# Gated selective-scan image block with convolution, permuted rows and residual

A Trainium2 kernel in raw Bass, and a series of changes to it. Each change is traced through the code, then its result is given.

The sixteen images run as PH = 8 phases of NB = 2 images, and each engine (SP, Pool, ACT, DVE, PE) has its own instruction stream with a cycle function that overlaps the scan of phase i with the projection and convolution of phase i + 1. PE writes the PSUM tiles pj, sg, st and tp, ACT and DVE drain them, DVE does the convolution, chunked scan, token weights and gating, and Pool scales weights and issues the indirect scatter and gather DMAs. Rows are permuted through the DRAM scratch tensors xt_d, yt_d and cd_d. The SBUF tile big holds the exponentiated decays and, from W_OFF on, the token weights, while crow holds the C rows and later the gathered y rows. The engines are ordered against each other by semaphores, most of whose thresholds grow with the phase number i.

## The inputs

The reference program's inputs, by name, type and shape:

~~~text
x: float32 [16, 256, 32, 32]
L0_conv_W1: float32 [8, 16, 256]
L0_conv_b1: float32 [8, 16]
L0_conv_W2: float32 [8, 256, 16]
L0_conv_b2: float32 [8, 256]
L0_conv_Wg: float32 [8, 256]
L0_conv_bg: float32 [8]
L1_conv_in_proj_w: float32 [768, 256]
L1_conv_in_proj_b: float32 [768]
L1_conv_dw_w: float32 [256, 1, 3]
L1_conv_dw_b: float32 [256]
L1_conv_dbc_w: float32 [34, 256]
L1_conv_dbc_b: float32 [34]
L1_conv_A_log: float32 [2, 8]
L1_conv_Dparam: float32 [2]
L1_conv_mobius: float32 [2, 4]
L1_conv_out_proj_w: float32 [256, 256]
L1_conv_out_proj_b: float32 [256]
~~~

## The kernel

This version passes the check below. Parts that the changes do not touch are left out, as marked.

~~~python
import numpy as np
from contextlib import ExitStack
import concourse.bass as bass
from concourse import mybir
F32 = mybir.dt.float32
U32 = mybir.dt.uint32
ALU = mybir.AluOpType
ACT = mybir.ActivationFunctionType
AX = mybir.AxisListType
P = 128
B, C, IMG = 16, 256, 32
N = IMG * IMG
CT = C // P
H, S = 2, 8
E, R = 8, 16
NB = 2
PH = B // NB
NT = N // P
L = 16
CPT = P // L
NC = N // L
K1 = 1 + 2 * S
ROW = NB * (P + K1)
Q = NB * NT
HALF = 512
EPS = 1e-5
SEG, CUM, TOT = 0, Q * L, Q * L + Q
EEW = TOT + Q * CPT
CONST_WIDTHS = dict(ident=P, after=P, upto=P, ones=P, group=P, before=P, notbefore=P,
                    fromstart=L, chunk=CPT, causal=P, diag=L, gridcol=2 * NT)
CONST_AT = {}
# ... lines 32 to 35 left out
CONST_W = _at
PRM_P, PRM_A, PRM_B, PRM_BIAS, PRM_W = 0, 2, 4, 6, 12
# ... lines 38 to 50 left out
def build(nc, x_d, w1g_d, b1g_d, w2_d, b2_d, inw_d, inb_d, dww_d, dwb_d, dbcw_d, dbcb_d, alog_d,
          dpar_d, mob_d, outw_d, outb_d, const_d, out_d):
    with ExitStack() as ctx:
        def sb(name, width, dt=F32):
            return ctx.enter_context(nc.sbuf_tensor(name, [P, width], dt))
        def sem(name):
            return ctx.enter_context(nc.semaphore(name))
        def v(tensor, off, *dims, parts=P, p0=0):
            width = tensor.shape[1]
            assert off + sum(step * (count - 1) for step, count in dims) < width
            return bass.AP(tensor, p0 * width + off, [[width, parts]] + [list(d) for d in dims])
        xt_d = nc.dram_tensor("xt_scratch", [H * N, ROW], F32)
        yt_d = nc.dram_tensor("yt_scratch", [H * N, NB * P], F32)
        cd_d = nc.dram_tensor("cd_scratch", [H * N, S * NB], F32)
        CH = 4
# ... lines 66 to 93 left out
        W_OFF = S * EEW
        A_SUM, A_SQ = 400, 400 + B
        INB, DWW, DWB, OUTB, DBCB, ANEG, DPAR, MOB = 0, 6, 12, 14, 16, 50, 66, 68
        pj = [ctx.enter_context(nc.psum_tensor(f"pj{i}", [P, HALF], F32)) for i in range(4)]
        tp = [ctx.enter_context(nc.psum_tensor(f"tp{i}", [P, HALF], F32)) for i in range(2)]
        sg = ctx.enter_context(nc.psum_tensor("sg", [P, HALF], F32))
        st = ctx.enter_context(nc.psum_tensor("st", [P, HALF], F32))
        def const(name, *dims, off=0, parts=P):
            width = CONST_WIDTHS[name]
            return v(cst, CONST_AT[name] + off, *(dims or ((1, width),)), parts=parts)
# ... lines 104 to 156 left out
        A_U, R_U, G_U, E_U, O_U = NB * 4, H * NB * 2, NB * 4, NB * 4, NB * 4
        X_U, T_U, Y_U = NB * NT, H * NB * NT // 2, NB * H * 2
        AHEAD = 2
        def wait(eng, semaphore, value):
            if isinstance(value, int) and value <= 0:
                return
            eng.wait_ge(semaphore, value)
        def first(i):
            return isinstance(i, int) and i == 0
        def last_phase(i):
            return isinstance(i, int) and i == PH - 1
        def residual_at(i):
            return stage if last_phase(i) else rs
# ... lines 170 to 175 left out
        def x_view(par, b, ct, off=0, n=N):
            return v(xb[par], (b * CT + ct) * N + off, (1, n))
# ... lines 178 to 181 left out
        def _(sp):
            def bcast(src, n):
                return bass.AP(src.tensor, 0, [[0, P], [1, n]])
# ... lines 185 to 188 left out
            sp.dma_start(cst[:, :], const_d).then_inc(grid_in, 16)
            sp.dma_start(v(small, MOB, (1, 8)), bcast(mob_d, 8)).then_inc(grid_in, 16)
            for b in range(NB):
                load_x(0, 0, b)
            sp.dma_start(v(small, ANEG, (1, 16)), bcast(alog_d, 16)).then_inc(weights_in, 16)
            sp.dma_start(v(small, DPAR, (1, 2)), bcast(dpar_d, 2)).then_inc(weights_in, 16)
            sp.dma_start(v(small, DBCB, (1, H * K1)), bcast(dbcb_d, H * K1)).then_inc(weights_in, 16)
            sp.dma_start(v(small, INB, (1, 6)), inb_d).then_inc(weights_in, 16)
            sp.dma_start(v(small, DWW, (1, 6)), dww_d).then_inc(weights_in, 16)
            sp.dma_start(v(small, DWB, (1, 2)), dwb_d).then_inc(weights_in, 16)
            sp.dma_start(v(small, OUTB, (1, 2)), outb_d).then_inc(weights_in, 16)
            for b in range(NB):
                load_x(1, 1, b)
# ... lines 202 to 213 left out
            def store_c(i):
                sp.wait_ge(rows_scattered, 256 * (i + 1))
                sp.dma_start(bass.AP(cd_d, 0, [[S * NB, P], [P * S * NB, H * NT], [1, S * NB]]),
                             bass.AP(xt_d, NB * (P + 1 + S), [[ROW, P], [P * ROW, H * NT], [1, S * NB]])).then_inc(c_stored, 16)
            def load_rows(i):
                if first(i):
# ... lines 220 to 222 left out
                for off, width, loaded in ((NB * P, NB * K1, dbc_rows_in), (0, NB * P, x_rows_in)):
                    sp.dma_start(v(xp, off, (ROW, H * NT), (1, width)),
                                 bass.AP(xt_d, off, [[ROW, P], [P * ROW, H * NT], [1, width]])).then_inc(loaded, 16)
            def load_c(i, turned):
                sp.wait_ge(c_stored, 16 * (i + 1))
                wait(sp, y_full, turned)
                run = L * S * NB
                for h in range(H):
                    for c in range(CPT):
                        sp.dma_start(v(crow, h * NT * run, (run, NT), (1, run), parts=L, p0=c * L),
                                     bass.AP(cd_d, (h * NT * CPT + c) * run, [[0, L], [CPT * run, NT], [1, run]])).then_inc(crow_in[h], 16)
            def store_out(i, par, b):
                sp.wait_ge(out_ready, (i * NB + b + 1) * CT)
                at = i * NB + b
                dst = out_dram[:, at:at + 1] if isinstance(at, int) else out_dram[:, bass.ds(at, 1)]
                sp.dma_start(dst, v(xb[par], b * CT * N, (CT * N, 1), (N, CT), (1, N))).then_inc(out_stored[par][b], 16)
            def cycle(i, par, half, more):
                for h in range(H):
                    sp.wait_ge(r_drained, i * R_U + (h + 1) * 4)
                    sp.dma_start(bass.AP(yt_d, h * N * NB * P, [[NB * P, P], [P * NB * P, NT], [1, NB * P]]),
                                 v(rs, h * NT * NB * P, (NB * P, NT), (1, NB * P))).then_inc(y_stored[h], 16)
                if not last_phase(i):
                    store_c(i + 1)
                    load_rows(i + 1)
                store_out(i, par, 0)
                if not last_phase(i):
                    load_c(i + 1, i * Y_U + Y_U)
                store_out(i, par, 1)
                if more:
                    for b in range(NB):
                        sp.wait_ge(out_stored[par][b], 16 * (half + 1))
                        load_x(i + 2, par, b)
# ... lines 255 to 267 left out
        def _(pool):
            pool.wait_ge(params_ready, 1)
            def hold(semaphore, value):
                if isinstance(value, int) and value <= 0:
                    return
                pool.wait_ge(semaphore, value)
                pool.sem_inc(pool_passed, 1)
# ... lines 275 to 280 left out
            def weights_x(i, par, b):
                if not first(i):
                    hold(g_full, (i - 1) * G_U + (b + 1) * 4)
                scaled(par, b, 0, 0, wa_ready)
            def weights_gate(i, par, b):
                hold(a_full, i * A_U + (b + 1) * 4)
                scaled(par, b, 0, 2 * C, wg_ready)
            def weights_residual(i, par):
                hold(e_full, i * E_U)
                for b in range(NB):
                    scaled(par, b, 1, C, wr_ready)
            def scatter(i, tiles):
                for nt in tiles:
                    hold(stage_ready, i * NT + nt + 1)
                    if nt == 0:
                        hold(dbc_rows_in, 16 * i)
                        hold(x_rows_in, 16 * i)
                        hold(c_stored, 16 * i)
                    for h in range(H):
                        k = h * NT + nt
                        pool.indirect_dma_start(
                            out=xt_d.ap(), out_offset=bass.IndirectOffsetOnAxis(ap=idx[:, k:k + 1], axis=0),
                            in_=v(stage, (nt * H + h) * ROW, (1, ROW)), in_offset=None).then_inc(rows_scattered, 16)
            def gather(i, h):
                hold(y_stored[h], 16 * (i + 1))
                if h == 0:
                    hold(w_ready, H * (i + 1))
                for nt in range(NT):
                    k = h * NT + nt
                    pool.indirect_dma_start(
                        out=v(crow, k * NB * P, (1, NB * P)), out_offset=None, in_=yt_d.ap()[0:(h + 1) * N],
                        in_offset=bass.IndirectOffsetOnAxis(ap=idx[:, k:k + 1], axis=0)).then_inc(y_gathered[h], 16)
            def cycle(i, par, half):
                more = not last_phase(i)
                if more:
                    if not first(i):
                        hold(pcur_ready, i + 2)
                        weights_x(i + 1, 1 - par, 0)
                    weights_x(i + 1, 1 - par, 1)
                weights_residual(i, par)
                if more:
                    weights_gate(i + 1, 1 - par, 0)
                gather(i, 0)
                if more:
                    weights_gate(i + 1, 1 - par, 1)
                if more:
                    scatter(i + 1, range(0, 2))
                gather(i, 1)
                if more:
                    scatter(i + 1, range(2, NT))
            hold(pcur_ready, 1)
            for b in range(NB):
# ... lines 333 to 341 left out
        def _(act):
# ... lines 343 to 378 left out
            def project(i, par, b, ot):
                act.wait_ge(pcur_ready, i + 1)
                if b or not first(i):
                    act.wait_ge(conv_step[ot], (i * NB + b) * 3)
                for nt in range(2):
                    k = b * 4 + ot * 2 + nt
                    act.wait_ge(a_full, i * A_U + k + 1)
                    nc.scalar.activation(v(xs, ot * (N + 2) + 1 + nt * HALF, (1, HALF)), pj[k % 4][:, :], ACT.Silu,
                                         bias=bias(par, b, ot)).then_inc(a_drained, 1)
            def convolved(i, b):
                for ot in range(CT):
                    act.wait_ge(conv_step[ot], (i * NB + b + 1) * 3)
                    nc.scalar.activation(v(xf, ot * N, (1, N)), v(xf, ot * N, (1, N)), ACT.Silu,
                                         bias=v(small, DWB + ot, (1, 1))).then_inc(xf_ready, 1)
            def softplus(i):
                nc.scalar.preload_act_table_set("natural_log_exp_and_others")
                act.wait_ge(sp_v, i * 9 + 1)
                nc.scalar.activation(v(dts, 32, (1, 32)), v(dts, 0, (1, 32)), ACT.Exp, scale=-1.0).then_inc(sp_a, 1)
                act.wait_ge(sp_v, i * 9 + 2)
                nc.scalar.activation(v(dts, 96, (1, 32)), v(dts, 64, (1, 32)), ACT.Ln).then_inc(sp_a, 1)
            def decays(i, h):
                act.wait_ge(sg_full, i * H + h + 1)
                wait(act, w_ready, i * H + h)
                wait(act, hs_ready, (i * H + h) * NB * S)
                for s in range(S):
                    last = nc.scalar.activation(v(big, s * EEW, (1, EEW)), v(sg, 0, (1, EEW)), ACT.Exp,
                                                scale=v(small, ANEG + h * S + s, (1, 1)))
                last.then_inc(ee_ready, 1)
            def rows_out(i, b):
                if b == 0:
                    wait(act, rows_scattered, 256 * i)
                for nt in range(NT):
                    act.wait_ge(x_full, i * X_U + b * NT + nt + 1)
                    o = nt * H * ROW
                    nc.scalar.copy(v(stage, o + b * P, (ROW, H), (1, P)), v(tp[nt % 2], 0, (P, H), (1, P)))
                    nc.scalar.copy(v(stage, o + NB * P + b, (ROW, H), (NB, K1)),
                                   v(tp[nt % 2], 2 * P, (K1, H), (1, K1))).then_inc(x_drained, 1)
            def turned(i, h, ks):
                for k in ks:
                    u = h * 8 + k
                    act.wait_ge(t_full, i * T_U + u + 1)
                    wait(act, ch_used, i * T_U + u + 1 - CH)
                    nc.scalar.copy(v(ch, (u % CH) * 2 * P, (1, 2 * P)), v(tp[u % 2], 0, (1, 2 * P))).then_inc(t_drained, 1)
            def result(i, h, b):
                if h == 0 and b == 0:
                    wait(act, out_ready, i * NB * CT)
                act.wait_ge(ch_used, i * T_U + (h * NB + b) * 4 + 4)
                for e in range(2):
                    k = (h * NB + b) * 2 + e
                    nc.scalar.copy(v(rs, (h * NT + e) * NB * P + b * P, (2 * NB * P, 4), (1, P)),
                                   v(pj[k % 4], 0, (P, 4), (1, P))).then_inc(r_drained, 1)
            def results(i, h, turned_before=0):
# ... lines 431 to 433 left out
                result(i, h, 1)
            def gate(i, par, units):
                for k in units:
                    b, ct, nt = k // 4, k // 2 % 2, k % 2
                    if k == 0:
                        wait(act, o_full, i * O_U)
                    act.wait_ge(g_full, i * G_U + k + 1)
                    nc.scalar.activation(v(gt, (b * CT + ct) * N + nt * HALF, (1, HALF)), pj[k % 4][:, :], ACT.Silu,
                                         bias=bias(par, b, 4 + ct)).then_inc(g_drained, 1)
# ... lines 443 to 446 left out
            def residual(i, par, units=range(E_U)):
                if not last_phase(i):
                    for h in range(H):
                        act.wait_ge(y_stored[h], 16 * (i + 1))
                elif units[0] == 0:
                    act.wait_ge(rows_scattered, 256 * PH)
                for k in units:
                    ct, b, nt = k // 4, k // 2 % 2, k % 2
                    act.wait_ge(e_full, i * E_U + k + 1)
                    nc.scalar.activation(v(residual_at(i), (b * CT + ct) * N + nt * HALF, (1, HALF)), pj[k % 4][:, :], ACT.Silu,
                                         bias=bias(par, b, 2 + ct)).then_inc(e_drained, 1)
            def x_again(i, par):
                for b in range(NB):
                    o = (par * NB + b) * PRM_W
                    for ct in range(CT):
                        last = nc.scalar.activation(x_view(par, b, ct), x_view(par, b, ct), ACT.Identity,
                                                    bias=v(pcur, o + PRM_B + ct, (1, 1)), scale=v(pcur, o + PRM_A + ct, (1, 1)))
                    last.then_inc(x1_ready, 1)
            def output(i, b):
                act.wait_ge(z_ready, i * 4 + 3 + b)
                for ot in range(CT):
                    for nt in range(2):
                        k = b * 4 + ot * 2 + nt
                        act.wait_ge(o_full, i * O_U + k + 1)
                        nc.scalar.activation(v(rs, (b * CT + ot) * N + nt * HALF, (1, HALF)), pj[k % 4][:, :], ACT.Silu,
                                             bias=v(small, OUTB + ot, (1, 1))).then_inc(o_drained, 1)
            def cycle(i, par, half):
                more = not last_phase(i)
                decays(i, 0)
                if not first(i):
                    for k in range(2):
                        gate(i, par, range(2 * k, 2 * k + 2))
                        gate_again(i, 0, k)
                    gate(i, par, range(4, 6))
                decays(i, 1)
                if not first(i):
                    gate(i, par, range(6, 8))
                turned(i, 0, range(0, AHEAD))
                if not more:
                    residual(i, par, range(0, 4))
                if more:
                    for ot in range(CT):
                        project(i + 1, 1 - par, 0, ot)
                results(i, 0, AHEAD)
                if more:
                    convolved(i + 1, 0)
                    rows_out(i + 1, 0)
                    for ot in range(CT):
                        project(i + 1, 1 - par, 1, ot)
                if not more:
                    residual(i, par, range(4, 8))
                turned(i, 1, range(0, 4 + AHEAD))
                result(i, 1, 0)
                turned(i, 1, range(4 + AHEAD, 8))
                if more:
                    convolved(i + 1, 1)
                result(i, 1, 1)
                if more:
                    rows_out(i + 1, 1)
                for ct in range(CT):
                    gate_again(i, 1, ct)
                if more:
                    residual(i, par)
                x_again(i, par)
                output(i, 0)
                output(i, 1)
                if more:
                    softplus(i + 1)
            for ot in range(CT):
                project(0, 0, 0, ot)
            convolved(0, 0)
            for ot in range(CT):
                project(0, 0, 1, ot)
            rows_out(0, 0)
            gate(0, 0, range(0, 4))
            convolved(0, 1)
            rows_out(0, 1)
            gate(0, 0, range(4, 8))
            for ct in range(CT):
                gate_again(0, 0, ct)
            softplus(0)
            phases(act, cycle)
        @block.vector
        def _(dve):
# ... lines 531 to 592 left out
            MINE = 4 * H * NT
# ... lines 594 to 616 left out
            U = CT * B
            MEAN, SQ, T = 1024, 1024 + U, 1024 + 2 * U
# ... lines 619 to 637 left out
            MG, RSTD = v(dts, 32, (1, U)), v(dts, 128, (1, U))
# ... lines 639 to 665 left out
            SC, A_, B_ = v(dts, 96, (1, U)), v(dts, 160, (1, U)), v(dts, 192, (1, U))
# ... lines 667 to 698 left out
                if not (isinstance(i, int) and i < 2):
                    dve.wait_ge(x1_ready, (i - 1) * NB)
                    dve.wait_ge(e_drained, (i - 1) * E_U)
                src = (v(prm, i * NB * PRM_W, (1, NB * PRM_W)) if isinstance(i, int)
                       else prm[:, bass.ds(i * (NB * PRM_W), NB * PRM_W)])
                nc.vector.tensor_copy(v(pcur, par * NB * PRM_W, (1, NB * PRM_W)), src).then_inc(pcur_ready, 1)
            def convolve(i, b):
                for ot in range(CT):
                    step = (i * NB + b) * 3
                    dst = v(xf, ot * N, (1, N))
                    tap = lambda k: v(xs, ot * (N + 2) + k, (1, N))
                    wt = lambda k: v(small, DWW + ot * 3 + k, (1, 1))
                    dve.wait_ge(a_drained, i * A_U + b * 4 + ot * 2 + 2)
                    wait(dve, x_full, i * X_U + b * NT)
                    nc.vector.tensor_scalar(dst, tap(0), wt(0), None, ALU.mult).then_inc(conv_step[ot], 1)
                    for k in (1, 2):
                        dve.wait_ge(conv_step[ot], step + k)
                        nc.vector.scalar_tensor_tensor(dst, tap(k), wt(k), dst, ALU.mult, ALU.add).then_inc(conv_step[ot], 1)
            def add_bias(i):
                for nt in range(NT):
                    dve.wait_ge(x_drained, i * X_U + NT + nt + 1)
                    d = v(stage, nt * H * ROW + NB * P, (ROW, H), (NB, K1), (1, NB))
                    nc.vector.tensor_tensor(d, d, v(small, DBCB, (K1, H), (1, K1), (0, NB)), ALU.add).then_inc(stage_ready, 1)
            HQ = H * Q
            AXO, UO, WO, LO, MO, DO = 0, 32, 64, 96, 128, 192
            DB, DBE, CS = 0, Q * S, 2 * Q * S
            def part(h, off):
                return h * NT * ROW + NB * P + off
            def softplus(i):
                d = lambda off: v(dts, off, (1, HQ))
                s0 = i * 9
                dve.wait_ge(dbc_rows_in, 16 * (i + 1))
                wait(dve, sg_full, i * H)
                for h in range(H):
                    raw = v(xp, part(h, 0), (1, NB), (ROW, NT))
                    last = nc.vector.scalar_tensor_tensor(v(dts, AXO + h * Q, (NT, NB), (1, NT)), raw, -1.0, raw, ALU.mult, ALU.max)
                last.then_inc(sp_v, 1)
                dve.wait_ge(sp_a, i * 2 + 1)
                nc.vector.tensor_scalar(d(WO), d(UO), 1.0, None, ALU.add).then_inc(sp_v, 1)
                dve.wait_ge(sp_v, s0 + 2)
                nc.vector.tensor_scalar(d(MO), d(WO), 1.0, None, ALU.is_equal).then_inc(sp_v, 1)
                dve.wait_ge(sp_v, s0 + 3)
                dve.wait_ge(sp_a, i * 2 + 2)
                nc.vector.tensor_tensor(d(LO), d(LO), d(MO), ALU.add).then_inc(sp_v, 1)
                nc.vector.scalar_tensor_tensor(d(WO), d(WO), -1.0, d(MO), ALU.add, ALU.add).then_inc(sp_v, 1)
                dve.wait_ge(sp_v, s0 + 5)
                nc.vector.reciprocal(d(WO), d(WO)).then_inc(sp_v, 1)
                dve.wait_ge(sp_v, s0 + 6)
                nc.vector.tensor_tensor(d(LO), d(LO), d(WO), ALU.mult).then_inc(sp_v, 1)
                dve.wait_ge(sp_v, s0 + 7)
                nc.vector.tensor_tensor(d(LO), d(LO), d(UO), ALU.mult).then_inc(sp_v, 1)
                dve.wait_ge(sp_v, s0 + 8)
                for h in range(H):
                    last = nc.vector.scalar_tensor_tensor(
                        v(dts, DO + h * Q, (NT, NB), (1, NT)), v(xp, part(h, 0), (1, NB), (ROW, NT)), 0.0,
                        v(dts, LO + h * Q, (NT, NB), (1, NT)), ALU.max, ALU.add)
                last.then_inc(sp_v, 1)
                dve.wait_ge(sp_v, s0 + 9)
                nc.vector.tensor_tensor(v(rseg, 0, (L, HQ), (1, L)), v(dts, DO, (1, HQ), (0, L)),
                                        const("fromstart", (0, HQ), (1, L)), ALU.mult).then_inc(r_ready, 1)
                nc.vector.tensor_tensor(v(rtot, 0, (CPT, HQ), (1, CPT)), v(dts, DO, (1, HQ), (0, CPT)),
                                        const("chunk", (0, HQ), (1, CPT)), ALU.mult).then_inc(r_ready, 1)
            def scans(i, h, b):
                ih = i * H + h
                dve.wait_ge(st_full, ih * NB + b + 1)
                wait(dve, t_full, (ih - 1) * 8 + (b + 1) * 4)
                for s in range(S):
                    nc.vector.tensor_tensor_scan(
                        v(hs, (b * (NC + 1) + 1) * S + s, (S, NC)), v(big, s * EEW + TOT + b * NC, (1, NC)),
                        v(st, s, (S, NC)), 0.0, ALU.mult, ALU.add).then_inc(hs_ready, 1)
            def factors(i, h):
                ih = i * H + h
# ... lines 771 to 774 left out
                last.then_inc(bc_step, 1)
                dve.wait_ge(ee_ready, ih + 1)
                dve.wait_ge(bc_step, ih * 3 + 1)
                nc.vector.tensor_tensor(v(bc8, DBE, (S, Q), (1, S)), v(bc8, DB, (S, Q), (1, S)),
                                        v(big, SEG + L - 1, (L, Q), (EEW, S)), ALU.mult).then_inc(bc_step, 1)
                for b in range(NB):
                    last = nc.vector.tensor_tensor(
                        v(bc8, CS + b * NT * S, (S, NT), (1, S)), v(xp, part(h, NB * (1 + S) + b), (ROW, NT), (NB, S)),
                        v(big, CUM + b * NT, (1, NT), (EEW, S)), ALU.mult)
                last.then_inc(bc_step, 1)
                wait(dve, st_full, ih * NB)
                dve.wait_ge(bc_step, ih * 3 + 2)
                nc.vector.tensor_tensor(v(bblk, 0, (CPT * S, Q), (S, CPT), (1, S)), v(bc8, DBE, (S, Q), (0, CPT), (1, S)),
                                        const("chunk", (0, Q), (1, CPT), (0, S)), ALU.mult).then_inc(bblk_ready, 1)
            def turned_factors(i, h):
                ih = i * H + h
                dve.wait_ge(bc_step, ih * 3 + 3)
                wait(dve, t_full, ih * 8)
                nc.vector.tensor_tensor(v(cblk, 0, (CPT * S, Q), (S, CPT), (1, S)), v(bc8, CS, (S, Q), (0, CPT), (1, S)),
                                        const("chunk", (0, Q), (1, CPT), (0, S)), ALU.mult).then_inc(cblk_ready, 1)
            def token_weights(i, h):
                ih = i * H + h
                at = ih * 6
                dve.wait_ge(ee_ready, ih + 1)
                dve.wait_ge(crow_in[h], 16 * CPT * (i + 1))
                for b in range(NB):
                    nc.vector.tensor_tensor(
                        v(big, W_OFF + b * NT * L, (Q * L, S), (L, NT), (1, L)),
                        v(big, SEG + b * NT * L, (EEW, S), (L, NT), (1, L)),
                        v(crow, h * NT * L * S * NB + b, (NB, S), (L * S * NB, NT), (S * NB, L)), ALU.mult).then_inc((m_step, w_ready)[b], 1)
                dve.wait_ge(m_step, at + 1)
                dve.wait_ge(w_ready, ih + 1)
                W = v(big, W_OFF, (Q * L, S), (L, Q), (1, L))
                nc.vector.tensor_tensor(W, W, v(bc8, DB, (1, S), (S, Q), (0, L)), ALU.mult).then_inc(m_step, 1)
                n = S * Q * L
                for k in (1, 2):
                    n //= 2
                    dve.wait_ge(m_step, at + 1 + k)
                    nc.vector.tensor_tensor(v(big, W_OFF, (1, n)), v(big, W_OFF, (1, n)), v(big, W_OFF + n, (1, n)),
                                            ALU.add).then_inc(m_step, 1)
                dve.wait_ge(m_step, at + 4)
                nc.vector.scalar_tensor_tensor(v(m16, 0, (L, Q), (1, L)), const("diag", (0, Q), (1, L)),
                                               v(small, DPAR + h, (1, 1)), v(big, W_OFF, (L, Q), (1, L)),
                                               ALU.mult, ALU.add).then_inc(m_step, 1)
                dve.wait_ge(m_step, at + 5)
                nc.vector.tensor_tensor(m16[:, :], m16[:, :], v(big, W_OFF + Q * L, (1, Q * L)), ALU.add).then_inc(m_step, 1)
                dve.wait_ge(m_step, at + 6)
                wait(dve, ch_used, ih * 8)
                nc.vector.tensor_tensor(v(mblk, 0, (P, Q), (L, CPT), (1, L)), v(m16, 0, (L, Q), (0, CPT), (1, L)),
                                        const("causal", (0, Q), (L, CPT), (1, L)), ALU.mult).then_inc(mblk_ready, 1)
            def gated(i, h, b):
                dve.wait_ge(g_ready, (i * NB + b) * CT + h + 1)
                for nq in range(2):
                    k = (h * NB + b) * 2 + nq
                    dve.wait_ge(y_full, i * Y_U + k + 1)
                    half_gate = v(gt, (b * CT + h) * N + nq * HALF, (1, HALF))
                    nc.vector.tensor_tensor(half_gate, v(tp[k % 2], 0, (1, HALF)), half_gate, ALU.mult).then_inc(y_drained, 1)
            def add_residual(i, h, b):
                o = (b * CT + h) * N
                dve.wait_ge(y_drained, i * Y_U + h * 4 + b * 2 + 2)
                dve.wait_ge(e_drained, i * E_U + h * 4 + b * 2 + 2)
                nc.vector.tensor_tensor(v(gt, o, (1, N)), v(gt, o, (1, N)), v(residual_at(i), o, (1, N)), ALU.add).then_inc(z_ready, 1)
            def output(i, par, b):
                dve.wait_ge(x1_ready, i * NB + b + 1)
                for ot in range(CT):
                    dve.wait_ge(o_drained, i * O_U + b * 4 + ot * 2 + 2)
                    nc.vector.tensor_tensor(x_view(par, b, ot), x_view(par, b, ot), v(rs, (b * CT + ot) * N, (1, N)),
                                            ALU.add).then_inc(out_ready, 1)
            def cycle(i, par, half):
                more = not last_phase(i)
                if more and not first(i):
                    take_params(i + 1, 1 - par)
                factors(i, 0)
                turned_factors(i, 0)
                scans(i, 0, 0)
                scans(i, 0, 1)
                token_weights(i, 0)
                factors(i, 1)
                if more:
                    convolve(i + 1, 0)
                turned_factors(i, 1)
                scans(i, 1, 0)
                token_weights(i, 1)
                scans(i, 1, 1)
                if more:
                    convolve(i + 1, 1)
                    add_bias(i + 1)
                for b in range(NB):
                    gated(i, 0, b)
                for b in range(NB):
                    add_residual(i, 0, b)
                for b in range(NB):
                    gated(i, 1, b)
                    add_residual(i, 1, b)
                output(i, par, 0)
                if more:
                    softplus(i + 1)
                output(i, par, 1)
# ... lines 873 to 885 left out
        def _(pe):
            U = CT * B
            MEAN, T = 1024, 1024 + 2 * U
# ... lines 889 to 893 left out
            pe.wait_ge(setup_v, V_STATS)
            nc.tensor.matmul(v(tp[0], 0, (1, 2 * U)), const("group"), v(rs, MEAN, (1, 2 * U)), start=True, stop=True).then_inc(setup_p, 1)
            pe.wait_ge(setup_v, V_Y)
            for ct in range(CT):
# ... lines 898 to 902 left out
            nc.tensor.transpose(v(tp[0], 0, (1, B)), v(bc8, 8, (1, P), parts=B), ident16)
            nc.tensor.transpose(v(tp[0], P, (1, B), parts=E), v(bc8, 0, (1, E), parts=B), ident16).then_inc(setup_p, 1)
            pe.wait_ge(setup_v, V_HIDT)
            for ct in range(CT):
# ... lines 907 to 910 left out
            pe.wait_ge(setup_v, V_STATS2)
            nc.tensor.matmul(v(tp[0], 0, (1, 2 * U)), const("group"), v(rs, MEAN, (1, 2 * U)), start=True, stop=True).then_inc(setup_p, 1)
            pe.wait_ge(setup_v, V_Q)
            for ot in range(6):
# ... lines 915 to 919 left out
            def pj_slot(k, own, own_base, before):
                if k < 4:
                    if before:
                        wait(pe, before[0], before[1] - 3 + k)
                else:
                    pe.wait_ge(own, own_base + k - 3)
                return pj[k % 4]
            def tp_slot(k, own, own_base, before):
                if k < 2:
                    if before:
                        wait(pe, before[0], before[1] - 1 + k)
                else:
                    pe.wait_ge(own, own_base + k - 1)
                return tp[k % 2]
# ... lines 934 to 938 left out
            def project(i, par, half, b, before, units=range(4)):
                for k in units:
                    if k == 0:
                        pe.wait_ge(x_in[par][b], 16 * (PH // 2 + half + 1))
                        pe.wait_ge(wa_ready, i * NB + b + 1)
                    o = pj_slot(k, a_drained, i * A_U + b * 4, before)
                    part(o, par, b, 0, k // 2, k % 2).then_inc(a_full, 1)
            def rows(i, b, before, tiles=range(NT)):
                pe.wait_ge(xf_ready, (i * NB + b + 1) * CT)
                for nt in tiles:
# ... lines 949 to 952 left out
                    for ct in range(CT):
                        last = nc.tensor.matmul(v(o, 2 * P, (1, H * K1)), tile(ct), v(dbcw, ct * H * K1, (1, H * K1)),
                                                start=(ct == 0), stop=(ct == CT - 1))
                    last.then_inc(x_full, 1)
            def segments(i, h):
                wait(pe, ee_ready, i * H + h)
                nc.tensor.matmul(v(sg, SEG, (1, Q * L)), const("after"), v(rseg, h * Q * L, (1, Q * L)), start=True, stop=True)
                nc.tensor.matmul(v(sg, CUM, (1, Q)), const("upto"), v(dts, 192 + h * Q, (1, Q)), start=True, stop=True)
                nc.tensor.matmul(v(sg, TOT, (1, Q * CPT)), const("ones"), v(rtot, h * Q * CPT, (1, Q * CPT)),
                                 start=True, stop=True).then_inc(sg_full, 1)
            def x_rows(h, b, g):
                return v(xp, (h * NT + g) * ROW + b * P, (1, P))
            def chunk_sums(i, h, b):
                wait(pe, hs_ready, ((i * H + h) * NB + b) * S)
                if h == 0 and b == 0:
                    pe.wait_ge(x_rows_in, 16 * (i + 1))
                pe.wait_ge(bblk_ready, i * H + h + 1)
                for g in range(NT):
                    last = nc.tensor.matmul(v(st, g * CPT * S, (1, CPT * S)), x_rows(h, b, g),
                                            v(bblk, (b * NT + g) * CPT * S, (1, CPT * S)), start=True, stop=True)
                last.then_inc(st_full, 1)
            def turn(i, h, k, before):
                b, gp = divmod(k, 4)
                o = tp_slot(k, t_drained, i * T_U + h * 8, before)
                if gp == 0:
                    pe.wait_ge(cblk_ready, i * H + h + 1)
                    pe.wait_ge(hs_ready, ((i * H + h) * NB + b + 1) * S)
                nc.tensor.transpose(v(o, 0, (1, P)), v(cblk, (b * NT + 2 * gp) * CPT * S, (1, P)), const("ident"))
                nc.tensor.transpose(v(o, P, (1, P)), v(hs, (b * (NC + 1) + 2 * gp * CPT) * S, (1, P)), const("ident")).then_inc(t_full, 1)
            def within(i, h, b, tiles, before):
                if tiles[0] == 0:
                    pj_slot(2 * b + 1, None, None, before)
                    pe.wait_ge(mblk_ready, i * H + h + 1)
                for g in tiles:
                    gp, e = divmod(g, 2)
# ... lines 988 to 999 left out
            def results(i, h, before_t, before_r, turned_before=0, between=None):
                for k in range(turned_before, 2):
                    turn(i, h, k, before_t)
                for b in range(NB):
# ... lines 1004 to 1008 left out
                    if b == 0:
                        turn(i, h, 4, before_t)
                        turn(i, h, 5, before_t)
                        if between:
                            between()
            def gate(i, par, units, before):
                for k in units:
                    b = k // 4
                    if k % 4 == 0:
                        pe.wait_ge(wg_ready, i * NB + b + 1)
                    o = pj_slot(k, g_drained, i * G_U, before)
                    part(o, par, b, 0, k // 2 % 2, k % 2).then_inc(g_full, 1)
            def residual(i, par, units, before, restart=0):
                pe.wait_ge(wr_ready, (i + 1) * NB)
                for k in units:
                    o = pj_slot(k - restart, e_drained, i * E_U + restart, before)
                    part(o, par, k // 2 % 2, 1, k // 4, k % 2).then_inc(e_full, 1)
            def turn_back(i, h, before, images=range(NB)):
                pe.wait_ge(y_gathered[h], 128 * (i + 1))
                for k in (h * 4 + b * 2 + half for b in images for half in range(2)):
                    b, nq = k // 2 % 2, k % 2
                    o = tp_slot(k, y_drained, i * Y_U, before)
                    for e in range(4):
                        last = nc.tensor.transpose(v(o, e * P, (1, P)), v(crow, (h * NT + nq * 4 + e) * NB * P + b * P, (1, P)), const("ident"))
                    last.then_inc(y_full, 1)
            def output(i, before):
                for k in range(O_U):
                    b, ot, nt = k // 4, k // 2 % 2, k % 2
                    if k % 4 == 0:
                        pe.wait_ge(z_ready, i * 4 + 3 + b)
                    o = pj_slot(k, o_drained, i * O_U, before)
                    for h in range(CT):
                        last = nc.tensor.matmul(o[:, :], v(outw, h * C + ot * P, (1, P)),
                                                v(gt, (b * CT + h) * N + nt * HALF, (1, HALF)), start=(h == 0), stop=(h == CT - 1))
                    last.then_inc(o_full, 1)
            def cycle(i, par, half):
                more = not last_phase(i)
                nxt = (i + 1, 1 - par, half + par)
                before_g = (o_drained, i * O_U)
                before_t = (x_drained, X_U) if first(i) else (y_drained, i * Y_U)
                g_all = (g_drained, (i + 1) * G_U)
                if not first(i):
                    gate(i, par, range(0, 2), before_g)
                pe.wait_ge(r_ready, i * 2 + 2)
                segments(i, 0)
                if first(i):
                    chunk_sums(i, 0, 0)
                    segments(i, 1)
                    chunk_sums(i, 0, 1)
                else:
                    gate(i, par, range(2, 4), before_g)
                    chunk_sums(i, 0, 0)
                    segments(i, 1)
                    gate(i, par, range(4, 5), before_g)
                    chunk_sums(i, 0, 1)
                    gate(i, par, range(5, 8), before_g)
                for k in range(AHEAD):
                    turn(i, 0, k, before_t)
                if not more:
                    residual(i, par, range(0, 4), g_all)
                elif not first(i):
                    project(*nxt, 0, g_all)
                results(i, 0, before_t, (a_drained, (i + 1) * A_U + 4) if more else (e_drained, i * E_U + 4), AHEAD,
                        between=lambda: chunk_sums(i, 1, 0))
                r_half = (r_drained, i * R_U + 4)
                t_half = (t_drained, i * T_U + 8)
                r_all = (r_drained, (i + 1) * R_U)
                t_all = (t_drained, (i + 1) * T_U)
                if more:
                    project(*nxt, 1, r_half, range(0, 2))
                if more:
                    for k in range(2):
                        rows(i + 1, 0, t_half, range(4 * k, 4 * k + 4))
                        project(*nxt, 1, r_half, range(2 + k, 3 + k))
                    chunk_sums(i, 1, 1)
                else:
                    chunk_sums(i, 1, 1)
                    residual(i, par, range(4, 8), r_half, restart=4)
                results(i, 1, (x_drained, (i + 1) * X_U + NT) if more else t_half,
                        (a_drained, (i + 2) * A_U) if more else (e_drained, (i + 1) * E_U))
                if more:
                    for k in range(4):
                        rows(i + 1, 1, t_all, range(2 * k, 2 * k + 2))
                        residual(i, par, range(k, k + 1), r_all)
                    turn_back(i, 0, (x_drained, (i + 2) * X_U))
                    residual(i, par, range(4, 6), None)
                    turn_back(i, 1, None, (0,))
                    residual(i, par, range(6, 8), None)
                    turn_back(i, 1, None, (1,))
                    output(i, (e_drained, (i + 1) * E_U))
                else:
                    turn_back(i, 0, t_all)
                    turn_back(i, 1, None)
                    output(i, r_all)
# ... lines 1103 to 1110 left out
V_MOB = 6
V_STATS = 54
V_VAR1 = 58
V_Y = 62
V_MAX = 65
V_HID = 69
V_HIDT = 70
V_STATS2 = 85
V_VAR2 = 89
V_DIAG = 35
V_Q = 92
P_EXPERT = 4
def kernel(**inputs):
# ... lines 1124 to 1127 left out
    def by_tile(a):
        return np.ascontiguousarray(a.reshape(-1, P, a.shape[-1]).transpose(1, 0, 2))
    def column(a):
        return np.ascontiguousarray(a.reshape(-1, P).T)
# ... lines 1132 to 1153 left out
    for name, a in arrays.items():
        a = np.ascontiguousarray(a)
        feeds[f"in_{name}"] = a
        args.append(nc.dram_tensor(f"in_{name}", a.shape, mybir.dt.from_np(a.dtype), kind="ExternalInput").ap())
    out = nc.dram_tensor("out_0", (B, C, N), F32, kind="ExternalOutput").ap()
# ... lines 1159 to 1162 left out
~~~

## The check

Each version is built for the chip and then run in the instruction-level simulator with its race detector on. The run must end, and the outputs must be finite and agree with the reference within bounds. A version can fail by a data race (a PSUM bank conflict among them), a semaphore race, a deadlock, NaN or inf, wrong values, a read of memory that it has not written, or a refusal by the build. The simulator fills memory that was never written with NaN and refuses most reads of bytes that still belong to an earlier tile.

## Change 1, to the kernel above

~~~diff
--- before.py
+++ after.py
@@ -1029,7 +1029,7 @@
                     b, nq = k // 2 % 2, k % 2
                     o = tp_slot(k, y_drained, i * Y_U, before)
                     for e in range(4):
-                        last = nc.tensor.transpose(v(o, e * P, (1, P)), v(crow, (h * NT + nq * 4 + e) * NB * P + b * P, (1, P)), const("ident"))
+                        last = nc.tensor.transpose(v(o, e * P, (1, P)), v(big, (h * NT + nq * 4 + e) * NB * P + b * P, (1, P)), const("ident"))
                     last.then_inc(y_full, 1)
             def output(i, before):
                 for k in range(O_U):
@@ -1047,8 +1047,6 @@
                 before_g = (o_drained, i * O_U)
                 before_t = (x_drained, X_U) if first(i) else (y_drained, i * Y_U)
                 g_all = (g_drained, (i + 1) * G_U)
-                if not first(i):
-                    gate(i, par, range(0, 2), before_g)
                 pe.wait_ge(r_ready, i * 2 + 2)
                 segments(i, 0)
                 if first(i):
@@ -1056,7 +1054,7 @@
                     segments(i, 1)
                     chunk_sums(i, 0, 1)
                 else:
-                    gate(i, par, range(2, 4), before_g)
+                    gate(i, par, range(0, 4), before_g)
                     chunk_sums(i, 0, 0)
                     segments(i, 1)
                     gate(i, par, range(4, 5), before_g)
~~~

The change makes turn_back transpose from big instead of crow, and issues the first two gate units on PE after segments(i, 0) rather than before the r_ready wait. Two things are to be checked: whether gate(i, par, range(0, 4)) in its new place keeps PE and ACT able to progress, and whether big holds the rows gather fetched when turn_back reads it.

PE now waits for r_ready at 2 * i + 2, runs segments(i, 0), then gate(i, par, range(0, 4)). r_ready comes from DVE's softplus(i) in cycle i - 1, which waits for sg_full at i * H, the segments of earlier phases. ACT runs decays(i, 0) before its first gate units, so it consumes in the order PE now produces. All four units have k < 4, so pj_slot asks only for o_drained up to i * O_U, which ACT's output(i - 1, 1) completes. Both engines progress.

gather writes `out=v(crow, k * NB * P, (1, NB * P))`, and y_gathered[h] at 128 * (i + 1) counts those eight DMAs. turn_back now reads the same columns of big. There decays(i, 1) wrote S * EEW = 3200 columns of Exp results, and token_weights works from W_OFF = 3200 on. Head 0 reads columns 0 to 2047, all decays; head 1 reads 2048 to 4095, decays followed by token weights.

These columns are written, so nothing is refused. gated multiplies them by the gate, output projects them, and the result carries decay factors and token weights in place of scan rows.

Verdict: it gives wrong values.

Result: the version gave wrong values.

~~~text
output 0 (16, 256, 32, 32): relative error 2.735e-01 (under 2e-2 is asked for); farthest at (6, 55, 7, 9): -0.28612983226776123 for 12.249344825744629
~~~

## Change 2, to the kernel above

~~~diff
--- before.py
+++ after.py
@@ -391,15 +391,17 @@
                     nc.scalar.activation(v(xf, ot * N, (1, N)), v(xf, ot * N, (1, N)), ACT.Silu,
                                          bias=v(small, DWB + ot, (1, 1))).then_inc(xf_ready, 1)
             def softplus(i):
-                nc.scalar.preload_act_table_set("natural_log_exp_and_others")
                 act.wait_ge(sp_v, i * 9 + 1)
                 nc.scalar.activation(v(dts, 32, (1, 32)), v(dts, 0, (1, 32)), ACT.Exp, scale=-1.0).then_inc(sp_a, 1)
                 act.wait_ge(sp_v, i * 9 + 2)
                 nc.scalar.activation(v(dts, 96, (1, 32)), v(dts, 64, (1, 32)), ACT.Ln).then_inc(sp_a, 1)
             def decays(i, h):
                 act.wait_ge(sg_full, i * H + h + 1)
-                wait(act, w_ready, i * H + h)
-                wait(act, hs_ready, (i * H + h) * NB * S)
+                if h == 0:
+                    wait(act, y_full, i * Y_U)
+                else:
+                    act.wait_ge(w_ready, i * H + h)
+                    act.wait_ge(hs_ready, (i * H + h) * NB * S)
                 for s in range(S):
                     last = nc.scalar.activation(v(big, s * EEW, (1, EEW)), v(sg, 0, (1, EEW)), ACT.Exp,
                                                 scale=v(small, ANEG + h * S + s, (1, 1)))
@@ -497,9 +499,9 @@
                     residual(i, par, range(4, 8))
                 turned(i, 1, range(0, 4 + AHEAD))
                 result(i, 1, 0)
+                if more:
+                    convolved(i + 1, 1)
                 turned(i, 1, range(4 + AHEAD, 8))
-                if more:
-                    convolved(i + 1, 1)
                 result(i, 1, 1)
                 if more:
                     rows_out(i + 1, 1)
~~~

The change drops the activation-table preload from softplus, makes decays for h == 0 wait on y_full instead of w_ready and hs_ready, and moves convolved(i + 1, 1) before the last two turned units. Two things are to be checked: whether y_full at i * Y_U follows every earlier read of big, and whether conv_step reaches convolved's count without those turned units.

In phase i - 1, factors reads SEG and CUM of big, scans reads TOT, and token_weights reads SEG. All Y_U = 8 y_full come from turn_back. turn_back(i - 1, 0) needs gathers that Pool issues after holding w_ready at 2 * i, so both products are done. Earlier on PE, which completes matmuls in program order, turn(i - 1, 1, 4) waited for hs_ready at 32 * i, every scan, and turn(i - 1, 1, 0) for cblk_ready, given after bc_step's third increment, so factors is done. ACT's output(i - 1, 1) already waited for an o_full behind turn_back, so the new wait blocks nothing.

convolved(i + 1, 1) needs DVE's convolve(i + 1, 1). Ahead of it, token_weights(i, 1) needs ch_used for head 0 only, and scans(i, 1, 1) needs chunk_sums(i, 1, 1). Its a_drained comes from an earlier ACT project, its x_full from rows(i + 1, 0). PE issues chunk_sums and rows before results(i, 1), so undrained turned units stop neither.

The Trainium skill, page "ScalarE: Activation LUTs", says the compiler places the needed table loads, so softplus keeps its tables.

Verdict: it passes the check.

Result: the version passed the check.

## Change 3, to the kernel above

~~~diff
--- before.py
+++ after.py
@@ -310,13 +310,26 @@
                     pool.indirect_dma_start(
                         out=v(crow, k * NB * P, (1, NB * P)), out_offset=None, in_=yt_d.ap()[0:(h + 1) * N],
                         in_offset=bass.IndirectOffsetOnAxis(ap=idx[:, k:k + 1], axis=0)).then_inc(y_gathered[h], 16)
+            def weigh(i, h):
+                hold(ee_ready, i * H + h + 1)
+                hold(crow_in[h], 16 * CPT * (i + 1))
+                hold(m_step, (i * H + h) * 3)
+                for s in range(S):
+                    for b in range(NB):
+                        last = nc.gpsimd.tensor_tensor(
+                            v(big, W_OFF + (s * Q + b * NT) * L, (L, NT), (1, L)),
+                            v(big, s * EEW + SEG + b * NT * L, (L, NT), (1, L)),
+                            v(crow, h * NT * L * S * NB + s * NB + b, (L * S * NB, NT), (S * NB, L)), ALU.mult)
+                last.then_inc(w_ready, 1)
             def cycle(i, par, half):
                 more = not last_phase(i)
+                weigh(i, 0)
                 if more:
                     if not first(i):
                         hold(pcur_ready, i + 2)
                         weights_x(i + 1, 1 - par, 0)
                     weights_x(i + 1, 1 - par, 1)
+                weigh(i, 1)
                 weights_residual(i, par)
                 if more:
                     weights_gate(i + 1, 1 - par, 0)
@@ -497,9 +510,9 @@
                     residual(i, par, range(4, 8))
                 turned(i, 1, range(0, 4 + AHEAD))
                 result(i, 1, 0)
+                if more:
+                    convolved(i + 1, 1)
                 turned(i, 1, range(4 + AHEAD, 8))
-                if more:
-                    convolved(i + 1, 1)
                 result(i, 1, 1)
                 if more:
                     rows_out(i + 1, 1)
@@ -509,9 +522,9 @@
                     residual(i, par)
                 x_again(i, par)
                 output(i, 0)
+                if more:
+                    softplus(i + 1)
                 output(i, 1)
-                if more:
-                    softplus(i + 1)
             for ot in range(CT):
                 project(0, 0, 0, ot)
             convolved(0, 0)
@@ -708,9 +721,10 @@
                     dst = v(xf, ot * N, (1, N))
                     tap = lambda k: v(xs, ot * (N + 2) + k, (1, N))
                     wt = lambda k: v(small, DWW + ot * 3 + k, (1, 1))
-                    dve.wait_ge(a_drained, i * A_U + b * 4 + ot * 2 + 2)
-                    wait(dve, x_full, i * X_U + b * NT)
-                    nc.vector.tensor_scalar(dst, tap(0), wt(0), None, ALU.mult).then_inc(conv_step[ot], 1)
+                    if b == 0:
+                        dve.wait_ge(a_drained, i * A_U + ot * 2 + 2)
+                        wait(dve, x_full, i * X_U)
+                        nc.vector.tensor_scalar(dst, tap(0), wt(0), None, ALU.mult).then_inc(conv_step[ot], 1)
                     for k in (1, 2):
                         dve.wait_ge(conv_step[ot], step + k)
                         nc.vector.scalar_tensor_tensor(dst, tap(k), wt(k), dst, ALU.mult, ALU.add).then_inc(conv_step[ot], 1)
@@ -794,31 +808,16 @@
                                         const("chunk", (0, Q), (1, CPT), (0, S)), ALU.mult).then_inc(cblk_ready, 1)
             def token_weights(i, h):
                 ih = i * H + h
-                at = ih * 6
-                dve.wait_ge(ee_ready, ih + 1)
-                dve.wait_ge(crow_in[h], 16 * CPT * (i + 1))
-                for b in range(NB):
-                    nc.vector.tensor_tensor(
-                        v(big, W_OFF + b * NT * L, (Q * L, S), (L, NT), (1, L)),
-                        v(big, SEG + b * NT * L, (EEW, S), (L, NT), (1, L)),
-                        v(crow, h * NT * L * S * NB + b, (NB, S), (L * S * NB, NT), (S * NB, L)), ALU.mult).then_inc((m_step, w_ready)[b], 1)
-                dve.wait_ge(m_step, at + 1)
                 dve.wait_ge(w_ready, ih + 1)
                 W = v(big, W_OFF, (Q * L, S), (L, Q), (1, L))
                 nc.vector.tensor_tensor(W, W, v(bc8, DB, (1, S), (S, Q), (0, L)), ALU.mult).then_inc(m_step, 1)
-                n = S * Q * L
-                for k in (1, 2):
-                    n //= 2
-                    dve.wait_ge(m_step, at + 1 + k)
-                    nc.vector.tensor_tensor(v(big, W_OFF, (1, n)), v(big, W_OFF, (1, n)), v(big, W_OFF + n, (1, n)),
-                                            ALU.add).then_inc(m_step, 1)
-                dve.wait_ge(m_step, at + 4)
+                dve.wait_ge(m_step, ih * 3 + 1)
+                nc.vector.tensor_reduce(m16[:, :], v(big, W_OFF, (1, Q * L), (Q * L, S)), AX.X, ALU.add).then_inc(m_step, 1)
+                dve.wait_ge(m_step, ih * 3 + 2)
                 nc.vector.scalar_tensor_tensor(v(m16, 0, (L, Q), (1, L)), const("diag", (0, Q), (1, L)),
-                                               v(small, DPAR + h, (1, 1)), v(big, W_OFF, (L, Q), (1, L)),
+                                               v(small, DPAR + h, (1, 1)), v(m16, 0, (L, Q), (1, L)),
                                                ALU.mult, ALU.add).then_inc(m_step, 1)
-                dve.wait_ge(m_step, at + 5)
-                nc.vector.tensor_tensor(m16[:, :], m16[:, :], v(big, W_OFF + Q * L, (1, Q * L)), ALU.add).then_inc(m_step, 1)
-                dve.wait_ge(m_step, at + 6)
+                dve.wait_ge(m_step, ih * 3 + 3)
                 wait(dve, ch_used, ih * 8)
                 nc.vector.tensor_tensor(v(mblk, 0, (P, Q), (L, CPT), (1, L)), v(m16, 0, (L, Q), (0, CPT), (1, L)),
                                         const("causal", (0, Q), (L, CPT), (1, L)), ALU.mult).then_inc(mblk_ready, 1)
~~~

The change moves the first token-weight product to Pool, sums it with tensor_reduce, reorders convolved and softplus on ACT, and puts convolve's a_drained and x_full waits and its first tap under b == 0. Two things are to be checked: whether W_OFF in big is free whenever weigh's m_step hold passes, and whether conv_step[ot] and xf receive all that the b == 1 taps need.

weigh(i, h) holds m_step at (i * H + h) * 3, and each token_weights call increments m_step three times: the product with DB, the tensor_reduce, the scalar_tensor_tensor. The last reader of W_OFF is the tensor_reduce, the second increment, so the hold passes with W_OFF free.

In convolve the first tap and its `.then_inc(conv_step[ot], 1)` stand under `if b == 0:`. For i = 0, b = 0 brings conv_step[0] to 1 + 2 = 3. For b = 1, step is 3 and k = 1 waits for `step + k` = 4. The first tap used to supply that increment; the next one in this call stands behind the wait on the same stream, so DVE stops. ACT stops in convolved(0, 1), which waits for 6, and never reaches rows_out(0, 1). add_bias(0) needs x_drained above NT from it, scatter needs stage_ready from add_bias, and SP's store_c(0) needs rows_scattered at 256. Nothing moves again.

The b == 1 taps would also accumulate onto xf without their own tap(0), but the hang comes before they run.

Verdict: it deadlocks.

Result: the version deadlocked.

~~~text
DeadlockException: Deadlock detected!
simulate(): machine quiescent with 29 timeline(s) still parked — deadlock:
  core 0 I-105: parked on SemWait { wait: SyncWait { sync_type: semaphore, id: 110, ant_name: Some("rows_scattered"), wait_mode: sem_ge_imm, wait_value: Some(256), wait_reg: None }, receive_overhead_ns: 0 }
  core 0 I-1398: parked on SemWait { wait: SyncWait { sync_type: semaphore, id: 148, ant_name: Some("conv_step0"), wait_mode: sem_ge_imm, wait_value: Some(6), wait_reg: None }, receive_overhead_ns: 8 }
  core 0 I-1400: parked on DeviceAcquire { device: Engine { engine: Activation, component: WAIT_STAGE }, role: OTHER, parts: DeviceParts { mask: 65535, mode: 0 } }
  core 0 I-1402: parked on DeviceAcquire { device: Engine { engine: Activation, component: WAIT_STAGE }, role: OTHER, parts: DeviceParts { mask: 65535, mode: 0 } }
[cut]
~~~

## Change 4, to the kernel above

~~~diff
--- before.py
+++ after.py
@@ -310,13 +310,26 @@
                     pool.indirect_dma_start(
                         out=v(crow, k * NB * P, (1, NB * P)), out_offset=None, in_=yt_d.ap()[0:(h + 1) * N],
                         in_offset=bass.IndirectOffsetOnAxis(ap=idx[:, k:k + 1], axis=0)).then_inc(y_gathered[h], 16)
+            def weigh(i, h):
+                hold(ee_ready, i * H + h + 1)
+                hold(crow_in[h], 16 * CPT * (i + 1))
+                hold(m_step, (i * H + h) * 3)
+                for s in range(S):
+                    for b in range(NB):
+                        last = nc.gpsimd.tensor_tensor(
+                            v(big, W_OFF + (s * Q + b * NT) * L, (L, NT), (1, L)),
+                            v(big, s * EEW + SEG + b * NT * L, (L, NT), (1, L)),
+                            v(crow, h * NT * L * S * NB + s * NB + b, (L * S * NB, NT), (S * NB, L)), ALU.mult)
+                last.then_inc(w_ready, 1)
             def cycle(i, par, half):
                 more = not last_phase(i)
+                weigh(i, 0)
                 if more:
                     if not first(i):
                         hold(pcur_ready, i + 2)
                         weights_x(i + 1, 1 - par, 0)
                     weights_x(i + 1, 1 - par, 1)
+                weigh(i, 1)
                 weights_residual(i, par)
                 if more:
                     weights_gate(i + 1, 1 - par, 0)
@@ -794,31 +807,16 @@
                                         const("chunk", (0, Q), (1, CPT), (0, S)), ALU.mult).then_inc(cblk_ready, 1)
             def token_weights(i, h):
                 ih = i * H + h
-                at = ih * 6
-                dve.wait_ge(ee_ready, ih + 1)
-                dve.wait_ge(crow_in[h], 16 * CPT * (i + 1))
-                for b in range(NB):
-                    nc.vector.tensor_tensor(
-                        v(big, W_OFF + b * NT * L, (Q * L, S), (L, NT), (1, L)),
-                        v(big, SEG + b * NT * L, (EEW, S), (L, NT), (1, L)),
-                        v(crow, h * NT * L * S * NB + b, (NB, S), (L * S * NB, NT), (S * NB, L)), ALU.mult).then_inc((m_step, w_ready)[b], 1)
-                dve.wait_ge(m_step, at + 1)
                 dve.wait_ge(w_ready, ih + 1)
                 W = v(big, W_OFF, (Q * L, S), (L, Q), (1, L))
                 nc.vector.tensor_tensor(W, W, v(bc8, DB, (1, S), (S, Q), (0, L)), ALU.mult).then_inc(m_step, 1)
-                n = S * Q * L
-                for k in (1, 2):
-                    n //= 2
-                    dve.wait_ge(m_step, at + 1 + k)
-                    nc.vector.tensor_tensor(v(big, W_OFF, (1, n)), v(big, W_OFF, (1, n)), v(big, W_OFF + n, (1, n)),
-                                            ALU.add).then_inc(m_step, 1)
-                dve.wait_ge(m_step, at + 4)
+                dve.wait_ge(m_step, ih * 3 + 1)
+                nc.vector.tensor_reduce(m16[:, :], v(big, W_OFF, (1, Q * L), (Q * L, S)), AX.X, ALU.add).then_inc(m_step, 1)
+                dve.wait_ge(m_step, ih * 3 + 2)
                 nc.vector.scalar_tensor_tensor(v(m16, 0, (L, Q), (1, L)), const("diag", (0, Q), (1, L)),
-                                               v(small, DPAR + h, (1, 1)), v(big, W_OFF, (L, Q), (1, L)),
+                                               v(small, DPAR + h, (1, 1)), v(m16, 0, (L, Q), (1, L)),
                                                ALU.mult, ALU.add).then_inc(m_step, 1)
-                dve.wait_ge(m_step, at + 5)
-                nc.vector.tensor_tensor(m16[:, :], m16[:, :], v(big, W_OFF + Q * L, (1, Q * L)), ALU.add).then_inc(m_step, 1)
-                dve.wait_ge(m_step, at + 6)
+                dve.wait_ge(m_step, ih * 3 + 3)
                 wait(dve, ch_used, ih * 8)
                 nc.vector.tensor_tensor(v(mblk, 0, (P, Q), (L, CPT), (1, L)), v(m16, 0, (L, Q), (0, CPT), (1, L)),
                                         const("causal", (0, Q), (L, CPT), (1, L)), ALU.mult).then_inc(mblk_ready, 1)
~~~

The change moves the product of big and crow from DVE to a Pool function weigh, and replaces DVE's halving adds with one tensor_reduce into m16. Two things are to be checked: whether weigh's holds on ee_ready, crow_in and m_step can all be met at its places in Pool's order, and whether w_ready and m_step still order every reuse of big and crow.

weigh(i, 0) opens Pool's cycle. ee_ready needs decays(i, 0), hence segments(i, 0), whose preceding gates use weights from cycle i - 1. crow_in[0] needs load_c(i), which follows the scatter of phase i and turn_back(i - 1, 1). m_step at 6 * i is token_weights(i - 1, 1). Next, weights_x holds g_full up to 8 * i + 8; PE needs g_drained of units 0 to 3 for that, given before decays(i, 1). weigh(i, 1) needs decays(i, 1), which waits for weigh(i, 0) and head 0's scans, and m_step 6 * i + 3, incremented ahead of the ch_used wait.

w_ready is on weigh's last instruction. The Trainium skill, page "GPSIMD Engine Reference", says completion needs all eight cores, and each finishes its share of one instruction before the next. decays also waits for hs_ready, and scans follow turned_factors, which waited for the third bc_step, so factors' reads are in. W_OFF's last reader is the second of three m_step increments. gather(i, 0) writes crow after w_ready at 2 * i + 2. tensor_reduce sums the same S = 8 planes.

Verdict: it passes the check.

Result: the version passed the check.

## Change 5, on top of change 4

~~~diff
--- before.py
+++ after.py
@@ -295,7 +295,6 @@
                     if nt == 0:
                         hold(dbc_rows_in, 16 * i)
                         hold(x_rows_in, 16 * i)
-                        hold(c_stored, 16 * i)
                     for h in range(H):
                         k = h * NT + nt
                         pool.indirect_dma_start(
@@ -304,7 +303,8 @@
             def gather(i, h):
                 hold(y_stored[h], 16 * (i + 1))
                 if h == 0:
-                    hold(w_ready, H * (i + 1))
+                    hold(mblk_ready, H * (i + 1))
+                    hold(hs_ready, H * NB * S * (i + 1))
                 for nt in range(NT):
                     k = h * NT + nt
                     pool.indirect_dma_start(
~~~

The change removes scatter's hold on c_stored and makes gather(i, 0) hold on mblk_ready and hs_ready instead of w_ready. Two things are to be checked: whether store_c's reads of xt_d are finished, through the remaining waits, before scatter overwrites those rows, and whether the new holds put both weigh reads of crow before the gather and need no later Pool work.

scatter(i) stands in Pool's cycle i - 1, behind weigh(i - 1, 0). That call holds crow_in[0] at 16 * CPT * i = 128 * i, which needs all eight head 0 loads of load_c(i - 1). SP issues them only after c_stored has reached 16 * i, the completion of store_c(i - 1)'s copy out of xt_d. Pool reaches scatter(i) after that copy, and load_rows' two reads are still held through dbc_rows_in and x_rows_in.

mblk_ready gets one increment per token_weights call, so 2 * (i + 1) needs token_weights(i, 1), which starts by waiting for w_ready at 2 * i + 2. Both weigh calls have read crow by then. Its ch_used wait is 16 * i + 8, the count result(i, 0, 1) needed before the r_drained behind y_stored[0], on which gather has just held.

hs_ready at 32 * (i + 1) needs scans(i, 1, 1), hence chunk_sums(i, 1, 1) on PE. Ahead of that PE uses wa_ready from weights_x(i + 1, 1 - par, 1) or, in the last phase, wr_ready from weights_residual. Pool issues both before gather(i, 0), as it does scatter(i), whose rows_scattered rows_out(i + 1, 0) needs to drain PE's rows, so the holds ask for no later Pool work.

Verdict: it passes the check.

Result: the version passed the check.
